# A change to a kernel

A Trainium2 kernel in Tile. Each change is traced through the code before it is run; then its result is given, and at the end why.

## The reference

~~~python
import numpy as np
import jax
import jax.numpy as jnp
def _softmax(x, axis=-1):
    return jax.nn.softmax(x, axis=axis)
def _gelu(x):
    return jax.nn.gelu(x, approximate=True)
def _silu(x):
    return jax.nn.silu(x)
def _sigmoid(x):
    return jax.nn.sigmoid(x)
def _layernorm(x, axis=-1, eps=1e-05):
    m = jnp.mean(x, axis=axis, keepdims=True)
    v = jnp.var(x, axis=axis, keepdims=True)
    return (x - m) / jnp.sqrt(v + eps)
def _scatter_add(tgt, idx, src, axis=0):
    return tgt.at[idx].add(src)
def _segment_sum(src, seg, n):
    return jax.ops.segment_sum(src, seg, n)
kernel_name = 'mk_seq_postln_d1_jaxref_r8_642313'
def setup_inputs(seed: int=0):
    np.random.seed(seed)
    _w = jnp.asarray
    def _L0_attn_setup():
        import jax, jax.numpy as jnp
        import numpy as np
        D_MODEL = 128
        NUM_HEADS = 16
        HEAD_DIM = D_MODEL // NUM_HEADS
        ALPHA = 1.0
        key = jax.random.key(seed)
        ks = jax.random.split(key, 9)
        B, T, D = (2, 256, D_MODEL)
        s = 1.0 / np.sqrt(D)
        inp = {'x': jax.random.normal(ks[0], (B, T, D), dtype=jnp.float32), 'Wq': jax.random.uniform(ks[1], (D, D), jnp.float32, -s, s), 'bq': jax.random.uniform(ks[2], (D,), jnp.float32, -s, s), 'Wk': jax.random.uniform(ks[3], (D, D), jnp.float32, -s, s), 'bk': jax.random.uniform(ks[4], (D,), jnp.float32, -s, s), 'Wv': jax.random.uniform(ks[5], (D, D), jnp.float32, -s, s), 'bv': jax.random.uniform(ks[6], (D,), jnp.float32, -s, s), 'Wo': jax.random.uniform(ks[7], (D, D), jnp.float32, -s, s), 'bo': jax.random.uniform(ks[8], (D,), jnp.float32, -s, s)}
        return inp
    _L0_attn_in = _L0_attn_setup()
    def _L0_ffn_setup():
        import jax, jax.numpy as jnp
        import numpy as np
        D_IN, D_HID = (128, 512)
        def _ternary(key, shape):
            return jax.random.randint(key, shape, -1, 2).astype(jnp.float32)
        def _tlin(x, w, s):
            return jnp.einsum('bsi,oi->bso', x, w) * s
        key = jax.random.key(seed)
        ks = jax.random.split(key, 12)
        inv = lambda fan: 1.0 / np.sqrt(fan).astype(np.float32)
        return {'x': jax.random.normal(ks[0], (4, 256, D_IN), dtype=jnp.float32), 'w1_w': _ternary(ks[1], (D_HID, D_IN)), 'w1_s': jax.random.uniform(ks[2], (D_HID,), dtype=jnp.float32) * inv(D_IN), 'w2_w': _ternary(ks[3], (D_HID, D_IN)), 'w2_s': jax.random.uniform(ks[4], (D_HID,), dtype=jnp.float32) * inv(D_IN), 'h1_w': _ternary(ks[5], (D_HID, D_HID)), 'h1_s': jax.random.uniform(ks[6], (D_HID,), dtype=jnp.float32) * inv(D_HID), 'h2_w': _ternary(ks[7], (D_HID, D_HID)), 'h2_s': jax.random.uniform(ks[8], (D_HID,), dtype=jnp.float32) * inv(D_HID), 'w3_w': _ternary(ks[9], (D_IN, D_HID)), 'w3_s': jax.random.uniform(ks[10], (D_IN,), dtype=jnp.float32) * inv(D_HID)}
    _L0_ffn_in = _L0_ffn_setup()
    _d = {'L0_attn_x': _L0_attn_in['x'], 'L0_attn_Wq': _L0_attn_in['Wq'], 'L0_attn_bq': _L0_attn_in['bq'], 'L0_attn_Wk': _L0_attn_in['Wk'], 'L0_attn_bk': _L0_attn_in['bk'], 'L0_attn_Wv': _L0_attn_in['Wv'], 'L0_attn_bv': _L0_attn_in['bv'], 'L0_attn_Wo': _L0_attn_in['Wo'], 'L0_attn_bo': _L0_attn_in['bo'], 'L0_ffn_w1_w': _L0_ffn_in['w1_w'], 'L0_ffn_w1_s': _L0_ffn_in['w1_s'], 'L0_ffn_w2_w': _L0_ffn_in['w2_w'], 'L0_ffn_w2_s': _L0_ffn_in['w2_s'], 'L0_ffn_h1_w': _L0_ffn_in['h1_w'], 'L0_ffn_h1_s': _L0_ffn_in['h1_s'], 'L0_ffn_h2_w': _L0_ffn_in['h2_w'], 'L0_ffn_h2_s': _L0_ffn_in['h2_s'], 'L0_ffn_w3_w': _L0_ffn_in['w3_w'], 'L0_ffn_w3_s': _L0_ffn_in['w3_s']}
    _x0 = _d['L0_attn_x']
    _d['L0_attn_x'] = jax.random.normal(jax.random.fold_in(jax.random.key(seed), 1), (32, 256, 128), dtype=_x0.dtype)
    del _x0
    return _d
def reference(L0_attn_x, L0_attn_Wq, L0_attn_bq, L0_attn_Wk, L0_attn_bk, L0_attn_Wv, L0_attn_bv, L0_attn_Wo, L0_attn_bo, L0_ffn_w1_w, L0_ffn_w1_s, L0_ffn_w2_w, L0_ffn_w2_s, L0_ffn_h1_w, L0_ffn_h1_s, L0_ffn_h2_w, L0_ffn_h2_s, L0_ffn_w3_w, L0_ffn_w3_s):
    def _L0_attn_ref(x, Wq, bq, Wk, bk, Wv, bv, Wo, bo):
        import jax, jax.numpy as jnp
        import numpy as np
        D_MODEL = 128
        NUM_HEADS = 16
        HEAD_DIM = D_MODEL // NUM_HEADS
        ALPHA = 1.0
        B, T, D = x.shape
        H, hd = (NUM_HEADS, HEAD_DIM)
        def split_heads(y):
            return y.reshape(B, T, H, hd).transpose(0, 2, 1, 3)
        Q = split_heads(x @ Wq.T + bq)
        K = split_heads(x @ Wk.T + bk)
        V = split_heads(x @ Wv.T + bv)
        scores = jnp.einsum('bhid,bhjd->bhij', Q, K) / jnp.sqrt(jnp.float32(hd))
        t = jnp.arange(T)
        delta = t[:, None] - t[None, :]
        causal_mask = delta < 0
        decay = jnp.where(causal_mask, 0.0, -delta.astype(jnp.float32) ** ALPHA)
        scores = jnp.where(causal_mask, -jnp.inf, scores) + decay
        attn = jax.nn.softmax(scores, axis=-1)
        out = jnp.einsum('bhij,bhjd->bhid', attn, V)
        out = out.transpose(0, 2, 1, 3).reshape(B, T, D)
        return out @ Wo.T + bo
    def _L0_ffn_ref(x, w1_w, w1_s, w2_w, w2_s, h1_w, h1_s, h2_w, h2_s, w3_w, w3_s):
        import jax, jax.numpy as jnp
        import numpy as np
        D_IN, D_HID = (128, 512)
        def _ternary(key, shape):
            return jax.random.randint(key, shape, -1, 2).astype(jnp.float32)
        def _tlin(x, w, s):
            return jnp.einsum('bsi,oi->bso', x, w) * s
        h = jax.nn.silu(_tlin(x, w1_w, w1_s)) * _tlin(x, w2_w, w2_s)
        h = jax.nn.gelu(_tlin(h, h1_w, h1_s), approximate=False)
        h = jax.nn.gelu(_tlin(h, h2_w, h2_s), approximate=False)
        return _tlin(h, w3_w, w3_s)
    x = L0_attn_x
    x = _layernorm(x + _L0_attn_ref(x, L0_attn_Wq, L0_attn_bq, L0_attn_Wk, L0_attn_bk, L0_attn_Wv, L0_attn_bv, L0_attn_Wo, L0_attn_bo), axis=-1)
    x = _layernorm(x + _L0_ffn_ref(x, L0_ffn_w1_w, L0_ffn_w1_s, L0_ffn_w2_w, L0_ffn_w2_s, L0_ffn_h1_w, L0_ffn_h1_s, L0_ffn_h2_w, L0_ffn_h2_s, L0_ffn_w3_w, L0_ffn_w3_s), axis=-1)
    return x
_drawn_inputs = setup_inputs
def setup_inputs(seed=0):
    import zlib
    import numpy as np
    out = dict(_drawn_inputs(seed))
    spreads = {}
    factors = {'L0_attn_bq': 8.0,
     'L0_attn_bk': 8.0,
     'L0_ffn_w1_w': 8.0,
     'L0_ffn_w1_s': 8.0,
     'L0_ffn_w2_w': 8.0,
     'L0_ffn_w2_s': 8.0,
     'L0_ffn_h1_w': 8.0,
     'L0_ffn_h1_s': 8.0,
     'L0_ffn_h2_w': 8.0,
     'L0_ffn_h2_s': 8.0,
     'L0_ffn_w3_w': 8.0,
     'L0_ffn_w3_s': 8.0}
    for name, (base, spread) in spreads.items():
        noise = np.random.default_rng([zlib.crc32(name.encode()), seed]).standard_normal(out[name].shape)
        drawn = base * np.exp(spread * noise) if base else spread * noise
        out[name] = jnp.asarray(drawn.astype(out[name].dtype))
    for name, factor in factors.items():
        out[name] = (out[name] * factor).astype(out[name].dtype)
    return out
~~~

## The kernel

This version passes the check below.

~~~python
from contextlib import ExitStack
import concourse.bass as bass
import concourse.tile as tile
from concourse import mybir
from concourse.masks import make_identity
from concourse._compat import with_exitstack
F32 = mybir.dt.float32
F32R = mybir.dt.float32r
BF16 = mybir.dt.bfloat16
AF = mybir.ActivationFunctionType
ALU = mybir.AluOpType
AX = mybir.AxisListType
PSUM = bass.MemoryType.PSUM
P = 128
B, T, D = 32, 256, 128
H, HD = 16, 8
W = 8
LATER, EXTRA, ROWS1, ROWS2 = 52, 60, 62, 64
G, C = 4, 4
HID = 512
KC = HID // P
NPAIR = B // 2
TOK = 2 * T
NT = TOK // P
BIG = -(2.0**100)
EPS = 1e-5
@with_exitstack
def tile_attn_ffn(
    ctx: ExitStack,
    tc: tile.TileContext,
    x: bass.AP,
    wqT: bass.AP,
    wkT: bass.AP,
    wvT: bass.AP,
    woT: bass.AP,
    bq: bass.AP,
    bk: bass.AP,
    bv: bass.AP,
    bo: bass.AP,
    w1T: bass.AP,
    w2T: bass.AP,
    h1T: bass.AP,
    h2T: bass.AP,
    w3T: bass.AP,
    s1: bass.AP,
    s2: bass.AP,
    sh1: bass.AP,
    sh2: bass.AP,
    s3: bass.AP,
    out: bass.AP,
):
    nc = tc.nc
    const = ctx.enter_context(tc.tile_pool(name="const", bufs=1))
    xv = x.rearrange("(n t p) d -> n p t d", t=NT, p=P)
    ov = out.rearrange("(n t p) d -> n p t d", t=NT, p=P)
    enter = ctx.enter_context
    xpool = enter(tc.tile_pool(name="xin", bufs=4))
    stats = enter(tc.tile_pool(name="stats", bufs=3))
    xtp = enter(tc.tile_pool(name="xtp", bufs=2))
    hlp = enter(tc.tile_pool(name="hlp", bufs=1))
    mp = enter(tc.tile_pool(name="mp", bufs=2))
    def load_x(n):
        t = xpool.tile([P, NT, D], F32, name=f"x_{n}", tag="x")
        nc.sync.dma_start(out=t, in_=xv[n])
        return t
    xs = {0: load_x(0)}
    ident = const.tile([P, P], F32, name="ident")
    make_identity(nc, ident)
    ident_b = const.tile([P, P], BF16, name="ident_b")
    nc.vector.tensor_copy(ident_b, ident)
    half = const.tile([P, NT], F32, name="half")
    nc.gpsimd.memset(half, -0.5)
    qs = [const.tile([P, W, TOK], F32R, name=f"qs{i}") for i in range(2)]
    ks = [const.tile([P, W, TOK], F32R, name=f"ks{i}") for i in range(2)]
    wq_sb = const.tile([P, D], F32, name="wq_sb")
    wk_sb = const.tile([P, D], F32, name="wk_sb")
    bq_sb = const.tile([P, 1], F32, name="bq_sb")
    bk_sb = const.tile([P, 1], F32, name="bk_sb")
    wv_sb = const.tile([P, D], F32, name="wv_sb")
    bv_sb = const.tile([P, D], F32, name="bv_sb")
    wo_sb = const.tile([P, D], F32, name="wo_sb")
    bo_sb = const.tile([P, D], F32, name="bo_sb")
    tri_q = const.tile([P, P], BF16, name="tri_q")
    sctx = ctx.enter_context(ExitStack())
    setup = sctx.enter_context(tc.tile_pool(name="setup", bufs=1))
    raws = []
    for src, nm in ((wqT, "q"), (wkT, "k")):
        raw = setup.tile([P, D], F32, name=f"raw{nm}")
        nc.scalar.dma_start(out=raw, in_=src)
        raws.append(raw)
    for dst, src in ((bq_sb, bq), (bk_sb, bk)):
        for p in range(2):
            nc.scalar.dma_start(
                out=dst[64 * p : 64 * p + 64, :],
                in_=src.rearrange("(f p) d e -> p d e f", p=2)[p],
            )
    nc.scalar.dma_start(out=wv_sb, in_=wvT)
    nc.scalar.dma_start(out=bv_sb, in_=bv.to_broadcast([P, D]))
    nc.scalar.dma_start(out=bo_sb, in_=bo.to_broadcast([P, D]))
    for a in range(G):
        nc.scalar.dma_start(
            out=wo_sb[C * HD * a : C * HD * (a + 1), :],
            in_=woT[:, :, a, :].rearrange("c d o -> (c d) o"),
        )
    for raw, dst in zip(raws, (wq_sb, wk_sb)):
        nc.vector.tensor_copy(
            dst.rearrange("i (p d g) -> i p d g", p=2, g=W),
            raw.rearrange("i (g p d) -> i p d g", p=2, g=W),
        )
    nc.vector.tensor_scalar(wq_sb, wq_sb, HD**-0.5, None, ALU.mult)
    nc.vector.tensor_scalar(bq_sb, bq_sb, HD**-0.5, None, ALU.mult)
    def numbers(rows, step, nm):
        t = setup.tile([rows, TOK], F32, name=nm)
        nc.gpsimd.iota(
            t, pattern=[[0, 2], [step, T]], base=0, channel_multiplier=0,
            allow_small_or_imprecise_dtypes=True,
        )
        return t
    qrows, krows = numbers(2 * W, -1, "minus_i"), numbers(4 * W, 1, "j")
    nc.gpsimd.affine_select(
        out=qrows, in_=qrows, pattern=[[0, TOK]], base=-W, channel_multiplier=1,
        compare_op=ALU.is_ge, fill=1.0,
    )
    nc.gpsimd.affine_select(
        out=krows, in_=krows, pattern=[[0, TOK]], base=W - 1, channel_multiplier=-1,
        compare_op=ALU.is_ge, fill=1.0,
    )
    def within(value, lo, hi, nm):
        t = setup.tile([W, TOK], F32, name=nm)
        nc.gpsimd.memset(t, value)
        nc.gpsimd.affine_select(
            out=t, in_=t, pattern=[[0, 2], [1, T]], base=-lo, channel_multiplier=0,
            compare_op=ALU.is_ge, fill=0.0,
        )
        nc.gpsimd.affine_select(
            out=t, in_=t, pattern=[[0, 2], [-1, T]], base=hi, channel_multiplier=0,
            compare_op=ALU.is_ge, fill=0.0,
        )
        return t
    early = [within(1.0, P * h, P * h + 63, f"early{h}") for h in range(2)]
    late = [within(BIG, P * h + 64, P * h + 127, f"late{h}") for h in range(2)]
    def stack_constants(i, eng):
        nc.vector.memset(qs[i].bitcast(F32), 0.0)
        nc.gpsimd.memset(ks[i].bitcast(F32), 0.0)
        for p in range(2):
            for dst, rows, k in ((qs[i], qrows, 2), (ks[i], krows, 4)):
                at = 64 * p + EXTRA
                nc.sync.dma_start(out=dst[at : at + k, :, :].bitcast(F32), in_=rows)
            for h in range(2):
                at = 64 * p + LATER + h
                for dst, row in ((qs[i], early[h]), (ks[i], late[h])):
                    eng.dma_start(out=dst[at : at + 1, :, :].bitcast(F32), in_=row)
    stack_constants(0, nc.scalar)
    zero = setup.tile([P, P], F32, name="zero")
    nc.gpsimd.memset(zero, 0.0)
    tr = setup.tile([P, P], F32, name="tr")
    nc.gpsimd.affine_select(
        out=tr, in_=zero, pattern=[[-1, P]], base=0, channel_multiplier=1,
        compare_op=ALU.is_ge, fill=BIG,
    )
    nc.vector.tensor_copy(tri_q, tr)
    vaug = []
    for i in range(2):
        t = const.tile([P, NT, H, 32], F32, name=f"vaug{i}")
        nc.gpsimd.memset(t, 0.0)
        nc.gpsimd.memset(t[:, :, :, HD : HD + 1], 1.0)
        vaug.append(t)
    w1_sb = const.tile([P, HID], F32, name="w1_sb")
    w2_sb = const.tile([P, HID], F32, name="w2_sb")
    h1_sb = const.tile([P, KC, HID], F32, name="h1_sb")
    h2_sb = const.tile([P, KC, HID], F32, name="h2_sb")
    w3_sb = const.tile([P, KC, D], F32, name="w3_sb")
    s3_sb = const.tile([P, D], F32, name="s3_sb")
    sc = {}
    nc.gpsimd.dma_start(out=w1_sb, in_=w1T)
    nc.gpsimd.dma_start(out=w2_sb, in_=w2T)
    for nm, src in (("s1", s1), ("s2", s2), ("sh1", sh1), ("sh2", sh2)):
        sc[nm] = const.tile([P, KC], F32, name=nm)
        nc.gpsimd.dma_start(out=sc[nm], in_=src)
    nc.gpsimd.dma_start(out=s3_sb, in_=s3.to_broadcast([P, D]))
    nc.gpsimd.dma_start(out=h1_sb, in_=h1T.rearrange("(k p) o -> p k o", p=P))
    nc.gpsimd.dma_start(out=h2_sb, in_=h2T.rearrange("(k p) o -> p k o", p=P))
    nc.gpsimd.dma_start(out=w3_sb, in_=w3T.rearrange("(k p) o -> p k o", p=P))
    for k in range(KC):
        nc.gpsimd.tensor_tensor(w3_sb[:, k, :], w3_sb[:, k, :], s3_sb, ALU.mult)
    def layernorm(y, dst, nm):
        st = stats.tile([P, NT, 6], F32, name=f"st{nm}", tag="st")
        mv = stats.tile([P, NT, 2], F32, name=f"mv{nm}", tag="mv")
        rs = stats.tile([P, NT], F32, name=f"rs{nm}", tag="rs")
        for t in range(NT):
            nc.vector.bn_stats(st[:, t, :], y[:, t, :])
        for t in range(NT):
            nc.vector.bn_aggr(mv[:, t, :], st[:, t, :])
        nc.vector.tensor_scalar(rs, mv[:, :, 1], EPS, None, ALU.add)
        nc.gpsimd.tensor_tensor(rs, rs, half, ALU.pow)
        for t in range(NT):
            nc.vector.tensor_scalar(
                dst[:, t, :], y[:, t, :], mv[:, t, 0:1], rs[:, t : t + 1], ALU.subtract, ALU.mult
            )
    ps_s1 = enter(tc.tile_pool(name="ps_s1", bufs=1, space=PSUM))
    ps_s2 = enter(tc.tile_pool(name="ps_s2", bufs=1, space=PSUM))
    ps_w = enter(tc.tile_pool(name="ps_w", bufs=4, space=PSUM))
    def work(nm):
        return ps_w.tile([P, 512], F32, name=nm, tag="work")
    pin = tc.keep_in_program_order
    def mm(*args, **kw):
        return pin(nc.tensor.matmul(*args, **kw))
    def transpose(*args):
        return pin(nc.tensor.transpose(*args))
    def act(*args, **kw):
        return pin(nc.scalar.activation(*args, **kw))
    def act_copy(*args):
        return pin(nc.scalar.copy(*args))
    pairs = {}
    def halves(n, ps, bias, nm):
        hi = hlp.tile([P, TOK], F32R, name=f"{nm}hi_{n}", tag=f"{nm}hi")
        act(hi, ps, AF.Identity, bias=bias)
        lo = hlp.tile([P, TOK], F32R, name=f"{nm}lo_{n}", tag=f"{nm}lo")
        nc.vector.scalar_tensor_tensor(
            lo, ps, bias, hi.bitcast(F32), ALU.add, ALU.subtract
        )
        return hi, lo
    def stack(n):
        for nm, order in (("q", (0, 0, 1, 1)), ("k", (0, 1, 0, 1))):
            for r, part in enumerate(order):
                nc.sync.dma_start(
                    out=pairs[n][nm][r::W, :, :].bitcast(F32),
                    in_=pairs[n][nm + "s"][part].bitcast(F32),
                )
    def project(n):
        xn = xs[n]
        if n + 1 < NPAIR:
            xs[n + 1] = load_x(n + 1)
        pt = work(f"pxT_{n}")
        for t in range(NT):
            transpose(pt[:, t * P : (t + 1) * P], xn[:, t, :], ident)
        xT = xtp.tile([P, TOK], F32, name=f"xT_{n}", tag="xT")
        nc.vector.tensor_copy(xT, pt)
        for t in range(NT):
            nc.gpsimd.tensor_tensor(xn[:, t, :], xn[:, t, :], bo_sb, ALU.add)
        yield
        pq = work(f"pq_{n}")
        mm(pq, lhsT=wq_sb, rhs=xT, start=True, stop=True)
        q = halves(n, pq, bq_sb, "q")
        yield
        pk = work(f"pk_{n}")
        mm(pk, lhsT=wk_sb, rhs=xT, start=True, stop=True)
        k = halves(n, pk, bk_sb, "k")
        m = mp.tile([P, 2, 2, H], F32, name=f"m_{n}", tag="m")
        pairs[n] = dict(
            q=qs[n % 2], k=ks[n % 2], qs=q, ks=k, m=m, xT=xT, xb=xs.pop(n)
        )
    def project_values(n):
        xT, v = pairs[n]["xT"], vaug[n % 2]
        pairs[n]["v"] = v
        pv = work(f"pv_{n}")
        for t in range(NT):
            mm(
                pv[:, t * D : (t + 1) * D], lhsT=xT[:, t * P : (t + 1) * P], rhs=wv_sb,
                start=True, stop=True,
            )
        for t in range(NT):
            nc.vector.tensor_tensor(
                v[:, t, :, 0:HD],
                pv[:, t * D : (t + 1) * D].rearrange("p (h d) -> p h d", d=HD),
                bv_sb.rearrange("p (h d) -> p h d", d=HD),
                ALU.add,
            )
    def mask(s, width):
        mm(
            s, lhsT=ident_b, rhs=tri_q.unsqueeze(1).to_broadcast([P, width, P]),
            start=False, stop=True,
        )
    def row_maxima(n, i):
        q, k, m = (pairs[n][w] for w in "qkm")
        mv = m.rearrange("i b c (p g) -> i p g b c", p=2)
        a, part = divmod(i, 3)
        if part < 2:
            g = 2 * a + part
            s = ps_s1.tile([P, 2, 2, T], F32, name=f"s1_{n}_{g}", tag="s1")
            for b in range(2):
                for p in range(2):
                    rows = slice(64 * p, 64 * p + ROWS1)
                    mm(
                        s[:, p, b, :], lhsT=q[rows, g, b * T + P : (b + 1) * T],
                        rhs=k[rows, g, b * T : (b + 1) * T], start=(b == 0), stop=False,
                    )
            for p in range(2):
                mask(s[:, p, :, P:T], 2)
            nc.vector.tensor_reduce(mv[:, :, g, :, 1], s, AX.X, ALU.max, negate=True)
            return
        s = ps_s1.tile([P, 2, 2, 2, P], F32, name=f"s1_{n}_{a}d", tag="s1")
        for h in range(2):
            for b in range(2):
                for p in range(2):
                    rows = slice(64 * p, 64 * p + ROWS1)
                    i0 = b * T
                    mm(
                        s[:, p, h, b, :], lhsT=q[rows, 2 * a + h, i0 : i0 + P],
                        rhs=k[rows, 2 * a + h, i0 : i0 + P],
                        start=(h == 0 and b == 0), stop=False,
                    )
        for p in range(2):
            mask(s[:, p].rearrange("i h b j -> i (h b) j"), 4)
        nc.vector.tensor_reduce(
            mv[:, :, 2 * a : 2 * a + 2, :, 0], s, AX.X, ALU.max, negate=True
        )
    def maxima_to_rows(n):
        q, m = pairs[n]["q"], pairs[n]["m"]
        pm = work(f"pm_{n}")
        for t in range(NT):
            transpose(pm[0:H, t * P : (t + 1) * P], m[:, t // 2, t % 2, :], ident)
        hi = mp.tile([H, TOK], F32R, name=f"mhi_{n}", tag="mhi")
        act_copy(hi, pm[0:H, :])
        lo = mp.tile([H, TOK], F32R, name=f"mlo_{n}", tag="mlo")
        nc.vector.tensor_tensor(lo, pm[0:H, :], hi.bitcast(F32), ALU.subtract)
        for p in range(2):
            for r, part in enumerate((hi, lo)):
                at = 64 * p + ROWS1 + r
                nc.sync.dma_start(
                    out=q[at : at + 1, :, :].bitcast(F32),
                    in_=part[W * p : W * (p + 1), :].bitcast(F32),
                )
    def weigh(n, i):
        q, k = (pairs[n][w] for w in "qk")
        a, part = divmod(i, 3)
        es = pairs[n].setdefault(("e", a), [])
        if part < 2:
            g = 2 * a + part
            s = ps_s2.tile([P, 2, 2, T], F32, name=f"s2_{n}_{g}", tag="s2")
            for b in range(2):
                for p in range(2):
                    rows = slice(64 * p, 64 * p + ROWS2)
                    mm(
                        s[:, p, b, :], lhsT=k[rows, g, b * T : b * T + P],
                        rhs=q[rows, g, b * T : (b + 1) * T], start=(b == 0), stop=(b == 1),
                    )
            e = ep.tile([P, 2, 2, T], F32, name=f"e_{n}_{g}", tag="e")
            on_diagonal = e[:, :, :, 0:P].rearrange("j p b i -> j (p b) i")
        else:
            s = ps_s2.tile([P, 2, 2, 2, P], F32, name=f"s2_{n}_{a}d", tag="s2")
            for h in range(2):
                for b in range(2):
                    for p in range(2):
                        rows = slice(64 * p, 64 * p + ROWS2)
                        j0 = b * T + P
                        mm(
                            s[:, p, h, b, :], lhsT=k[rows, 2 * a + h, j0 : j0 + P],
                            rhs=q[rows, 2 * a + h, j0 : j0 + P],
                            start=(h == 0 and b == 0), stop=(h == 1 and b == 1),
                        )
            e = ep.tile([P, 2, 2, 2, P], F32, name=f"e_{n}_{a}d", tag="e")
            on_diagonal = e.rearrange("j p h b i -> j (p h b) i")
        act(e, s, AF.Exp)
        nc.gpsimd.affine_select(
            out=on_diagonal, in_=on_diagonal, pattern=[[0, on_diagonal.shape[1]], [1, P]],
            base=0, channel_multiplier=-1, compare_op=ALU.is_ge, fill=0.0,
        )
        es.append(e)
    def outputs(n, a):
        v = pairs[n]["v"]
        *first, second = pairs[n][("e", a)]
        pa = work(f"pa_{n}_{a}").rearrange("c (b i) -> c b i", b=2)
        for b in range(2):
            for jc in range(2):
                for c in range(C):
                    h, p = c // 2, c % 2
                    mm(
                        pa[32 * c : 32 * (c + 1), b, jc * P :],
                        lhsT=v[:, 2 * b + jc, C * a + c, :],
                        rhs=second[:, p, h, b, :] if jc else first[h][:, p, b, :],
                        start=(jc == 0), stop=(jc == 1), tile_position=(0, 32 * c),
                    )
            if b == 0:
                yield
        oT = op.tile([P, TOK], F32, name=f"oT_{n}_{a}", tag="oT")
        act_copy(oT, pa.rearrange("c b i -> c (b i)"))
        yield
        if a == 0:
            pairs[n]["on"] = op.tile([P, NT, D], F32, name=f"on_{n}", tag="on", bufs=1)
        on = pairs[n]["on"]
        po = work(f"pt_{n}_{a}").rearrange("i (t c d) -> i t c d", t=NT, c=C)
        for t in range(NT):
            transpose(po[:, t].rearrange("i c d -> i (c d)"), oT[:, t * P : (t + 1) * P], ident)
        rec = mp.tile([P, NT, C, 1], F32, name=f"rec_{n}_{a}", tag="rec")
        nc.vector.reciprocal(rec, po[:, :, :, HD : HD + 1])
        nc.vector.tensor_tensor(
            on[:, :, C * HD * a : C * HD * (a + 1)].rearrange("i t (c d) -> i t c d", d=HD),
            po[:, :, :, 0:HD], rec.to_broadcast([P, NT, C, HD]), ALU.mult,
        )
    def finish(n):
        on = pairs[n]["on"]
        pt = work(f"pon_{n}")
        for t in range(NT):
            transpose(pt[:, t * P : (t + 1) * P], on[:, t, :], ident)
        onT = op.tile([P, TOK], F32, name=f"onT_{n}", tag="onT", bufs=1)
        nc.vector.tensor_copy(onT, pt)
        yield
        po = work(f"po_{n}")
        for t in range(NT):
            mm(
                po[:, t * D : (t + 1) * D], lhsT=onT[:, t * P : (t + 1) * P], rhs=wo_sb,
                start=True, stop=True,
            )
        y = yp.tile([P, NT, D], F32, name=f"y_{n}", tag="y")
        nc.vector.tensor_tensor(
            y, po.rearrange("p (t d) -> p t d", d=D), pairs[n]["xb"], ALU.add
        )
        x1 = x1p.tile([P, NT, D], F32, name=f"x1_{n}", tag="x1")
        layernorm(y, x1, f"a_{n}")
        pairs[n] = dict(x1=x1)
    def turn(n):
        pt = work(f"px1T_{n}")
        for t in range(NT):
            transpose(pt[:, t * P : (t + 1) * P], pairs[n]["x1"][:, t, :], ident)
        x1T = xtp.tile([P, TOK], F32, name=f"x1T_{n}", tag="x1T")
        nc.vector.tensor_copy(x1T, pt)
        pairs[n]["x1T"] = x1T
    def feed(n):
        x1T = pairs[n]["x1T"]
        h0 = hp.tile([P, KC, TOK], F32, name=f"h0_{n}", tag="even")
        for o in range(KC):
            cols = slice(o * P, (o + 1) * P)
            pa = work(f"pw1_{n}_{o}")
            mm(pa, lhsT=w1_sb[:, cols], rhs=x1T, start=True, stop=True)
            pb = work(f"pw2_{n}_{o}")
            mm(pb, lhsT=w2_sb[:, cols], rhs=x1T, start=True, stop=True)
            sg = gp.tile([P, TOK], F32, name=f"sg_{n}_{o}", tag="sg")
            act(sg, pa, AF.Silu, scale=sc["s1"][:, o : o + 1])
            nc.vector.scalar_tensor_tensor(
                h0[:, o, :], pb, sc["s2"][:, o : o + 1], sg, ALU.mult, ALU.mult
            )
            yield
        h = h0
        for w, s, nm in ((h1_sb, sc["sh1"], "odd"), (h2_sb, sc["sh2"], "even")):
            got = hp.tile([P, KC, TOK], F32, name=f"h{nm}_{n}", tag=nm)
            for o in range(KC):
                ph = work(f"p{nm}_{n}_{o}")
                for k in range(KC):
                    mm(
                        ph, lhsT=w[:, k, o * P : (o + 1) * P], rhs=h[:, k, :],
                        start=(k == 0), stop=(k == KC - 1),
                    )
                act(got[:, o, :], ph, AF.Gelu, scale=s[:, o : o + 1])
                yield
            h = got
        po = work(f"pw3_{n}").rearrange("p (t d) -> p t d", d=D)
        for t in range(NT):
            for k in range(KC):
                mm(
                    po[:, t, :], lhsT=h[:, k, t * P : (t + 1) * P], rhs=w3_sb[:, k, :],
                    start=(k == 0), stop=(k == KC - 1),
                )
        pairs[n]["po"] = po
    def settle(n):
        y = yp.tile([P, NT, D], F32, name=f"y2_{n}", tag="y")
        nc.vector.tensor_tensor(y, pairs[n]["po"], pairs[n]["x1"], ALU.add)
        z = yp.tile([P, NT, D], F32, name=f"z_{n}", tag="z")
        layernorm(y, z, f"f_{n}")
        nc.sync.dma_start(out=ov[n], in_=z)
        del pairs[n]
    def run(gen):
        for _ in gen:
            pass
    for n in range(2):
        if n:
            stack_constants(1, nc.sync)
        run(project(n))
        stack(n)
        project_values(n)
    sctx.close()
    ep = enter(tc.tile_pool(name="ep", bufs=6))
    op = enter(tc.tile_pool(name="op", bufs=2))
    yp = enter(tc.tile_pool(name="yp", bufs=2))
    x1p = enter(tc.tile_pool(name="x1p", bufs=3))
    gp = enter(tc.tile_pool(name="gp", bufs=2))
    hp = enter(tc.tile_pool(name="hp", bufs=1))
    for i in range(3 * G):
        row_maxima(0, i)
    maxima_to_rows(0)
    for n in range(NPAIR):
        side = iter(())
        ahead = project(n + 2) if n + 2 < NPAIR else iter(())
        for i in range(3 * G):
            weigh(n, i)
            if n + 1 < NPAIR:
                row_maxima(n + 1, i)
            next(side, None)
            if n and i == 8:
                turn(n - 1)
            if n > 1 and i == 1:
                settle(n - 2)
            if i in (5, 7, 9):
                next(ahead, None)
            if i % 3 == 2:
                run(side)
                side = outputs(n, i // 3)
        run(ahead)
        if n + 2 < NPAIR:
            stack(n + 2)
        def rest():
            yield from side
            yield
            if n + 1 < NPAIR:
                maxima_to_rows(n + 1)
                yield
            if n + 2 < NPAIR:
                project_values(n + 2)
                yield
            yield from finish(n)
        due = rest()
        for _ in feed(n - 1) if n else ():
            next(due, None)
        run(due)
    settle(NPAIR - 2)
    turn(NPAIR - 1)
    run(feed(NPAIR - 1))
    settle(NPAIR - 1)
def kernel(**inputs):
    import numpy as np
    import concourse.bacc as bacc
    from concourse.bass_utils import run_bass_kernel_spmd as run
    a = {k.split("_", 1)[1]: np.asarray(v) for k, v in inputs.items()}
    def heads(w):
        w = w.reshape(G, C, HD, *w.shape[1:])
        return w.transpose(1, 2, 0, *range(3, w.ndim))
    def scale(s):
        return s.reshape(KC, P).T
    ins = {
        "x": a["attn_x"].reshape(B * T, D),
        "wqT": a["attn_Wq"].T,
        "wkT": a["attn_Wk"].T,
        "wvT": a["attn_Wv"].T,
        "woT": heads(a["attn_Wo"].T),
        "bq": heads(a["attn_bq"]),
        "bk": heads(a["attn_bk"]),
        "bv": a["attn_bv"].reshape(1, D),
        "bo": a["attn_bo"].reshape(1, D),
        "w1T": a["ffn_w1_w"].T,
        "w2T": a["ffn_w2_w"].T,
        "h1T": a["ffn_h1_w"].T,
        "h2T": a["ffn_h2_w"].T,
        "w3T": a["ffn_w3_w"].T,
        "s1": scale(a["ffn_w1_s"]),
        "s2": scale(a["ffn_w2_s"]),
        "sh1": scale(a["ffn_h1_s"]),
        "sh2": scale(a["ffn_h2_s"]),
        "s3": a["ffn_w3_s"].reshape(1, D),
    }
    nc = bacc.Bacc("TRN2", target_bir_lowering=False, num_devices=1)
    arrays, args = {}, []
    for name, v in ins.items():
        v = np.ascontiguousarray(v)
        arrays[f"in_{name}_dram"] = v
        args.append(
            nc.dram_tensor(
                f"in_{name}_dram", v.shape, mybir.dt.from_np(v.dtype), kind="ExternalInput"
            ).ap()
        )
    args.append(nc.dram_tensor("out_dram", (B * T, D), F32, kind="ExternalOutput").ap())
    with tile.TileContext(nc) as tc:
        tile_attn_ffn(tc, *args)
    r = run(nc, [arrays], core_ids=[0])
    return r.results[0]["out_dram"].reshape(B, T, D)
~~~

## The check

Each version is built for the chip and then run in the instruction-level simulator with its race detector on. The run must end, and the outputs must be finite and agree with the reference within bounds. A version can fail by a data race, a semaphore race, a deadlock, NaN or inf, wrong values, a read of memory that it has not written, or a refusal by the build. The simulator fills memory that was never written with NaN and refuses most reads of bytes that still belong to an earlier tile. Tile gives a tile its slot at its first write; tiles of one tag take their slots in the order in which the code first writes them, while other ready work may be reordered; a deadlock over slots is found when the kernel is built. The race detector takes semaphore waits and drains, with what follows from them, as order. Queue order serves between TensorE's matmuls and transposes, except in the row-tile case below; on another engine it does not order a compute instruction's write after an earlier compute instruction's read, whatever the distance. It also counts as data races, when nothing orders them, two engines on one PSUM bank and 32-partition quadrant, reads included; two matmuls from different row tiles of one tiling mode into one bank and quadrant; and two Pool instructions in which different Q7 cores both read or both write the same 16 partitions, the cores being counted from each operand's start partition. A wait on an engine's compute instruction covers its earlier compute instructions. Most reads of SBUF or PSUM bytes last written under another tensor's name are refused, padding included.

## Change 1, to the kernel above

~~~diff
--- before.py
+++ after.py
@@ -24,6 +24,12 @@
 NT = TOK // P
 BIG = -(2.0**100)
 EPS = 1e-5
+class InOrder:
+    def __init__(self, tc, engine):
+        self.tc, self.engine = tc, engine
+    def __getattr__(self, name):
+        call = getattr(self.engine, name)
+        return lambda *args, **kw: self.tc.keep_in_program_order(call(*args, **kw))
 @with_exitstack
 def tile_attn_ffn(
     ctx: ExitStack,
@@ -50,6 +56,7 @@
     out: bass.AP,
 ):
     nc = tc.nc
+    pe, vec, act, sp = (InOrder(tc, e) for e in (nc.tensor, nc.vector, nc.scalar, nc.sync))
     const = ctx.enter_context(tc.tile_pool(name="const", bufs=1))
     xv = x.rearrange("(n t p) d -> n p t d", t=NT, p=P)
     ov = out.rearrange("(n t p) d -> n p t d", t=NT, p=P)
@@ -61,17 +68,20 @@
     mp = enter(tc.tile_pool(name="mp", bufs=2))
     def load_x(n):
         t = xpool.tile([P, NT, D], F32, name=f"x_{n}", tag="x")
-        nc.sync.dma_start(out=t, in_=xv[n])
+        sp.dma_start(out=t, in_=xv[n])
         return t
     xs = {0: load_x(0)}
     ident = const.tile([P, P], F32, name="ident")
     make_identity(nc, ident)
     ident_b = const.tile([P, P], BF16, name="ident_b")
-    nc.vector.tensor_copy(ident_b, ident)
+    vec.tensor_copy(ident_b, ident)
     half = const.tile([P, NT], F32, name="half")
     nc.gpsimd.memset(half, -0.5)
+    nothing = const.tile([P, 1], F32, name="nothing")
+    nc.gpsimd.memset(nothing, 0.0)
     qs = [const.tile([P, W, TOK], F32R, name=f"qs{i}") for i in range(2)]
     ks = [const.tile([P, W, TOK], F32R, name=f"ks{i}") for i in range(2)]
+    vec.memset(qs[0].bitcast(F32), 0.0)
     wq_sb = const.tile([P, D], F32, name="wq_sb")
     wk_sb = const.tile([P, D], F32, name="wk_sb")
     bq_sb = const.tile([P, 1], F32, name="bq_sb")
@@ -86,29 +96,29 @@
     raws = []
     for src, nm in ((wqT, "q"), (wkT, "k")):
         raw = setup.tile([P, D], F32, name=f"raw{nm}")
-        nc.scalar.dma_start(out=raw, in_=src)
+        act.dma_start(out=raw, in_=src)
         raws.append(raw)
     for dst, src in ((bq_sb, bq), (bk_sb, bk)):
         for p in range(2):
-            nc.scalar.dma_start(
+            act.dma_start(
                 out=dst[64 * p : 64 * p + 64, :],
                 in_=src.rearrange("(f p) d e -> p d e f", p=2)[p],
             )
-    nc.scalar.dma_start(out=wv_sb, in_=wvT)
-    nc.scalar.dma_start(out=bv_sb, in_=bv.to_broadcast([P, D]))
-    nc.scalar.dma_start(out=bo_sb, in_=bo.to_broadcast([P, D]))
+    act.dma_start(out=wv_sb, in_=wvT)
+    act.dma_start(out=bv_sb, in_=bv.to_broadcast([P, D]))
+    act.dma_start(out=bo_sb, in_=bo.to_broadcast([P, D]))
     for a in range(G):
-        nc.scalar.dma_start(
+        act.dma_start(
             out=wo_sb[C * HD * a : C * HD * (a + 1), :],
             in_=woT[:, :, a, :].rearrange("c d o -> (c d) o"),
         )
     for raw, dst in zip(raws, (wq_sb, wk_sb)):
-        nc.vector.tensor_copy(
+        vec.tensor_copy(
             dst.rearrange("i (p d g) -> i p d g", p=2, g=W),
             raw.rearrange("i (g p d) -> i p d g", p=2, g=W),
         )
-    nc.vector.tensor_scalar(wq_sb, wq_sb, HD**-0.5, None, ALU.mult)
-    nc.vector.tensor_scalar(bq_sb, bq_sb, HD**-0.5, None, ALU.mult)
+    vec.tensor_scalar(wq_sb, wq_sb, HD**-0.5, None, ALU.mult)
+    vec.tensor_scalar(bq_sb, bq_sb, HD**-0.5, None, ALU.mult)
     def numbers(rows, step, nm):
         t = setup.tile([rows, TOK], F32, name=nm)
         nc.gpsimd.iota(
@@ -139,18 +149,14 @@
         return t
     early = [within(1.0, P * h, P * h + 63, f"early{h}") for h in range(2)]
     late = [within(BIG, P * h + 64, P * h + 127, f"late{h}") for h in range(2)]
-    def stack_constants(i, eng):
-        nc.vector.memset(qs[i].bitcast(F32), 0.0)
-        nc.gpsimd.memset(ks[i].bitcast(F32), 0.0)
+    def stack_constants(dst, rows, each, eng):
         for p in range(2):
-            for dst, rows, k in ((qs[i], qrows, 2), (ks[i], krows, 4)):
-                at = 64 * p + EXTRA
-                nc.sync.dma_start(out=dst[at : at + k, :, :].bitcast(F32), in_=rows)
+            at = 64 * p + EXTRA
+            eng.dma_start(out=dst[at : at + rows.shape[0] // W, :, :].bitcast(F32), in_=rows)
             for h in range(2):
                 at = 64 * p + LATER + h
-                for dst, row in ((qs[i], early[h]), (ks[i], late[h])):
-                    eng.dma_start(out=dst[at : at + 1, :, :].bitcast(F32), in_=row)
-    stack_constants(0, nc.scalar)
+                eng.dma_start(out=dst[at : at + 1, :, :].bitcast(F32), in_=each[h])
+    stack_constants(qs[0], qrows, early, sp)
     zero = setup.tile([P, P], F32, name="zero")
     nc.gpsimd.memset(zero, 0.0)
     tr = setup.tile([P, P], F32, name="tr")
@@ -158,7 +164,7 @@
         out=tr, in_=zero, pattern=[[-1, P]], base=0, channel_multiplier=1,
         compare_op=ALU.is_ge, fill=BIG,
     )
-    nc.vector.tensor_copy(tri_q, tr)
+    vec.tensor_copy(tri_q, tr)
     vaug = []
     for i in range(2):
         t = const.tile([P, NT, H, 32], F32, name=f"vaug{i}")
@@ -188,13 +194,13 @@
         mv = stats.tile([P, NT, 2], F32, name=f"mv{nm}", tag="mv")
         rs = stats.tile([P, NT], F32, name=f"rs{nm}", tag="rs")
         for t in range(NT):
-            nc.vector.bn_stats(st[:, t, :], y[:, t, :])
-        for t in range(NT):
-            nc.vector.bn_aggr(mv[:, t, :], st[:, t, :])
-        nc.vector.tensor_scalar(rs, mv[:, :, 1], EPS, None, ALU.add)
+            vec.bn_stats(st[:, t, :], y[:, t, :])
+        for t in range(NT):
+            vec.bn_aggr(mv[:, t, :], st[:, t, :])
+        vec.tensor_scalar(rs, mv[:, :, 1], EPS, None, ALU.add)
         nc.gpsimd.tensor_tensor(rs, rs, half, ALU.pow)
         for t in range(NT):
-            nc.vector.tensor_scalar(
+            vec.tensor_scalar(
                 dst[:, t, :], y[:, t, :], mv[:, t, 0:1], rs[:, t : t + 1], ALU.subtract, ALU.mult
             )
     ps_s1 = enter(tc.tile_pool(name="ps_s1", bufs=1, space=PSUM))
@@ -202,28 +208,21 @@
     ps_w = enter(tc.tile_pool(name="ps_w", bufs=4, space=PSUM))
     def work(nm):
         return ps_w.tile([P, 512], F32, name=nm, tag="work")
-    pin = tc.keep_in_program_order
-    def mm(*args, **kw):
-        return pin(nc.tensor.matmul(*args, **kw))
-    def transpose(*args):
-        return pin(nc.tensor.transpose(*args))
-    def act(*args, **kw):
-        return pin(nc.scalar.activation(*args, **kw))
-    def act_copy(*args):
-        return pin(nc.scalar.copy(*args))
     pairs = {}
+    def prepare(func):
+        act.activation(nothing, nothing, func)
     def halves(n, ps, bias, nm):
         hi = hlp.tile([P, TOK], F32R, name=f"{nm}hi_{n}", tag=f"{nm}hi")
-        act(hi, ps, AF.Identity, bias=bias)
+        act.activation(hi, ps, AF.Identity, bias=bias)
         lo = hlp.tile([P, TOK], F32R, name=f"{nm}lo_{n}", tag=f"{nm}lo")
-        nc.vector.scalar_tensor_tensor(
+        vec.scalar_tensor_tensor(
             lo, ps, bias, hi.bitcast(F32), ALU.add, ALU.subtract
         )
         return hi, lo
     def stack(n):
         for nm, order in (("q", (0, 0, 1, 1)), ("k", (0, 1, 0, 1))):
             for r, part in enumerate(order):
-                nc.sync.dma_start(
+                sp.dma_start(
                     out=pairs[n][nm][r::W, :, :].bitcast(F32),
                     in_=pairs[n][nm + "s"][part].bitcast(F32),
                 )
@@ -233,18 +232,18 @@
             xs[n + 1] = load_x(n + 1)
         pt = work(f"pxT_{n}")
         for t in range(NT):
-            transpose(pt[:, t * P : (t + 1) * P], xn[:, t, :], ident)
+            pe.transpose(pt[:, t * P : (t + 1) * P], xn[:, t, :], ident)
         xT = xtp.tile([P, TOK], F32, name=f"xT_{n}", tag="xT")
-        nc.vector.tensor_copy(xT, pt)
+        vec.tensor_copy(xT, pt)
         for t in range(NT):
             nc.gpsimd.tensor_tensor(xn[:, t, :], xn[:, t, :], bo_sb, ALU.add)
         yield
         pq = work(f"pq_{n}")
-        mm(pq, lhsT=wq_sb, rhs=xT, start=True, stop=True)
+        pe.matmul(pq, lhsT=wq_sb, rhs=xT, start=True, stop=True)
         q = halves(n, pq, bq_sb, "q")
         yield
         pk = work(f"pk_{n}")
-        mm(pk, lhsT=wk_sb, rhs=xT, start=True, stop=True)
+        pe.matmul(pk, lhsT=wk_sb, rhs=xT, start=True, stop=True)
         k = halves(n, pk, bk_sb, "k")
         m = mp.tile([P, 2, 2, H], F32, name=f"m_{n}", tag="m")
         pairs[n] = dict(
@@ -255,69 +254,69 @@
         pairs[n]["v"] = v
         pv = work(f"pv_{n}")
         for t in range(NT):
-            mm(
+            pe.matmul(
                 pv[:, t * D : (t + 1) * D], lhsT=xT[:, t * P : (t + 1) * P], rhs=wv_sb,
                 start=True, stop=True,
             )
         for t in range(NT):
-            nc.vector.tensor_tensor(
+            vec.tensor_tensor(
                 v[:, t, :, 0:HD],
                 pv[:, t * D : (t + 1) * D].rearrange("p (h d) -> p h d", d=HD),
                 bv_sb.rearrange("p (h d) -> p h d", d=HD),
                 ALU.add,
             )
     def mask(s, width):
-        mm(
+        pe.matmul(
             s, lhsT=ident_b, rhs=tri_q.unsqueeze(1).to_broadcast([P, width, P]),
             start=False, stop=True,
         )
-    def row_maxima(n, i):
+    def row_maxima(n, i, pool, tag):
         q, k, m = (pairs[n][w] for w in "qkm")
         mv = m.rearrange("i b c (p g) -> i p g b c", p=2)
         a, part = divmod(i, 3)
         if part < 2:
             g = 2 * a + part
-            s = ps_s1.tile([P, 2, 2, T], F32, name=f"s1_{n}_{g}", tag="s1")
+            s = pool.tile([P, 2, 2, T], F32, name=f"s1_{n}_{g}", tag=tag)
             for b in range(2):
                 for p in range(2):
                     rows = slice(64 * p, 64 * p + ROWS1)
-                    mm(
+                    pe.matmul(
                         s[:, p, b, :], lhsT=q[rows, g, b * T + P : (b + 1) * T],
                         rhs=k[rows, g, b * T : (b + 1) * T], start=(b == 0), stop=False,
                     )
             for p in range(2):
                 mask(s[:, p, :, P:T], 2)
-            nc.vector.tensor_reduce(mv[:, :, g, :, 1], s, AX.X, ALU.max, negate=True)
+            vec.tensor_reduce(mv[:, :, g, :, 1], s, AX.X, ALU.max, negate=True)
             return
-        s = ps_s1.tile([P, 2, 2, 2, P], F32, name=f"s1_{n}_{a}d", tag="s1")
+        s = pool.tile([P, 2, 2, 2, P], F32, name=f"s1_{n}_{a}d", tag=tag)
         for h in range(2):
             for b in range(2):
                 for p in range(2):
                     rows = slice(64 * p, 64 * p + ROWS1)
                     i0 = b * T
-                    mm(
+                    pe.matmul(
                         s[:, p, h, b, :], lhsT=q[rows, 2 * a + h, i0 : i0 + P],
                         rhs=k[rows, 2 * a + h, i0 : i0 + P],
                         start=(h == 0 and b == 0), stop=False,
                     )
         for p in range(2):
             mask(s[:, p].rearrange("i h b j -> i (h b) j"), 4)
-        nc.vector.tensor_reduce(
+        vec.tensor_reduce(
             mv[:, :, 2 * a : 2 * a + 2, :, 0], s, AX.X, ALU.max, negate=True
         )
     def maxima_to_rows(n):
         q, m = pairs[n]["q"], pairs[n]["m"]
         pm = work(f"pm_{n}")
         for t in range(NT):
-            transpose(pm[0:H, t * P : (t + 1) * P], m[:, t // 2, t % 2, :], ident)
+            pe.transpose(pm[0:H, t * P : (t + 1) * P], m[:, t // 2, t % 2, :], ident)
         hi = mp.tile([H, TOK], F32R, name=f"mhi_{n}", tag="mhi")
-        act_copy(hi, pm[0:H, :])
+        act.copy(hi, pm[0:H, :])
         lo = mp.tile([H, TOK], F32R, name=f"mlo_{n}", tag="mlo")
-        nc.vector.tensor_tensor(lo, pm[0:H, :], hi.bitcast(F32), ALU.subtract)
+        vec.tensor_tensor(lo, pm[0:H, :], hi.bitcast(F32), ALU.subtract)
         for p in range(2):
             for r, part in enumerate((hi, lo)):
                 at = 64 * p + ROWS1 + r
-                nc.sync.dma_start(
+                sp.dma_start(
                     out=q[at : at + 1, :, :].bitcast(F32),
                     in_=part[W * p : W * (p + 1), :].bitcast(F32),
                 )
@@ -331,7 +330,7 @@
             for b in range(2):
                 for p in range(2):
                     rows = slice(64 * p, 64 * p + ROWS2)
-                    mm(
+                    pe.matmul(
                         s[:, p, b, :], lhsT=k[rows, g, b * T : b * T + P],
                         rhs=q[rows, g, b * T : (b + 1) * T], start=(b == 0), stop=(b == 1),
                     )
@@ -344,14 +343,14 @@
                     for p in range(2):
                         rows = slice(64 * p, 64 * p + ROWS2)
                         j0 = b * T + P
-                        mm(
+                        pe.matmul(
                             s[:, p, h, b, :], lhsT=k[rows, 2 * a + h, j0 : j0 + P],
                             rhs=q[rows, 2 * a + h, j0 : j0 + P],
                             start=(h == 0 and b == 0), stop=(h == 1 and b == 1),
                         )
             e = ep.tile([P, 2, 2, 2, P], F32, name=f"e_{n}_{a}d", tag="e")
             on_diagonal = e.rearrange("j p h b i -> j (p h b) i")
-        act(e, s, AF.Exp)
+        act.activation(e, s, AF.Exp)
         nc.gpsimd.affine_select(
             out=on_diagonal, in_=on_diagonal, pattern=[[0, on_diagonal.shape[1]], [1, P]],
             base=0, channel_multiplier=-1, compare_op=ALU.is_ge, fill=0.0,
@@ -365,7 +364,7 @@
             for jc in range(2):
                 for c in range(C):
                     h, p = c // 2, c % 2
-                    mm(
+                    pe.matmul(
                         pa[32 * c : 32 * (c + 1), b, jc * P :],
                         lhsT=v[:, 2 * b + jc, C * a + c, :],
                         rhs=second[:, p, h, b, :] if jc else first[h][:, p, b, :],
@@ -374,17 +373,17 @@
             if b == 0:
                 yield
         oT = op.tile([P, TOK], F32, name=f"oT_{n}_{a}", tag="oT")
-        act_copy(oT, pa.rearrange("c b i -> c (b i)"))
+        act.copy(oT, pa.rearrange("c b i -> c (b i)"))
         yield
         if a == 0:
             pairs[n]["on"] = op.tile([P, NT, D], F32, name=f"on_{n}", tag="on", bufs=1)
         on = pairs[n]["on"]
         po = work(f"pt_{n}_{a}").rearrange("i (t c d) -> i t c d", t=NT, c=C)
         for t in range(NT):
-            transpose(po[:, t].rearrange("i c d -> i (c d)"), oT[:, t * P : (t + 1) * P], ident)
+            pe.transpose(po[:, t].rearrange("i c d -> i (c d)"), oT[:, t * P : (t + 1) * P], ident)
         rec = mp.tile([P, NT, C, 1], F32, name=f"rec_{n}_{a}", tag="rec")
-        nc.vector.reciprocal(rec, po[:, :, :, HD : HD + 1])
-        nc.vector.tensor_tensor(
+        vec.reciprocal(rec, po[:, :, :, HD : HD + 1])
+        vec.tensor_tensor(
             on[:, :, C * HD * a : C * HD * (a + 1)].rearrange("i t (c d) -> i t c d", d=HD),
             po[:, :, :, 0:HD], rec.to_broadcast([P, NT, C, HD]), ALU.mult,
         )
@@ -392,18 +391,18 @@
         on = pairs[n]["on"]
         pt = work(f"pon_{n}")
         for t in range(NT):
-            transpose(pt[:, t * P : (t + 1) * P], on[:, t, :], ident)
+            pe.transpose(pt[:, t * P : (t + 1) * P], on[:, t, :], ident)
         onT = op.tile([P, TOK], F32, name=f"onT_{n}", tag="onT", bufs=1)
-        nc.vector.tensor_copy(onT, pt)
+        vec.tensor_copy(onT, pt)
         yield
         po = work(f"po_{n}")
         for t in range(NT):
-            mm(
+            pe.matmul(
                 po[:, t * D : (t + 1) * D], lhsT=onT[:, t * P : (t + 1) * P], rhs=wo_sb,
                 start=True, stop=True,
             )
         y = yp.tile([P, NT, D], F32, name=f"y_{n}", tag="y")
-        nc.vector.tensor_tensor(
+        vec.tensor_tensor(
             y, po.rearrange("p (t d) -> p t d", d=D), pairs[n]["xb"], ALU.add
         )
         x1 = x1p.tile([P, NT, D], F32, name=f"x1_{n}", tag="x1")
@@ -412,9 +411,9 @@
     def turn(n):
         pt = work(f"px1T_{n}")
         for t in range(NT):
-            transpose(pt[:, t * P : (t + 1) * P], pairs[n]["x1"][:, t, :], ident)
+            pe.transpose(pt[:, t * P : (t + 1) * P], pairs[n]["x1"][:, t, :], ident)
         x1T = xtp.tile([P, TOK], F32, name=f"x1T_{n}", tag="x1T")
-        nc.vector.tensor_copy(x1T, pt)
+        vec.tensor_copy(x1T, pt)
         pairs[n]["x1T"] = x1T
     def feed(n):
         x1T = pairs[n]["x1T"]
@@ -422,50 +421,60 @@
         for o in range(KC):
             cols = slice(o * P, (o + 1) * P)
             pa = work(f"pw1_{n}_{o}")
-            mm(pa, lhsT=w1_sb[:, cols], rhs=x1T, start=True, stop=True)
+            pe.matmul(pa, lhsT=w1_sb[:, cols], rhs=x1T, start=True, stop=True)
             pb = work(f"pw2_{n}_{o}")
-            mm(pb, lhsT=w2_sb[:, cols], rhs=x1T, start=True, stop=True)
+            pe.matmul(pb, lhsT=w2_sb[:, cols], rhs=x1T, start=True, stop=True)
             sg = gp.tile([P, TOK], F32, name=f"sg_{n}_{o}", tag="sg")
-            act(sg, pa, AF.Silu, scale=sc["s1"][:, o : o + 1])
-            nc.vector.scalar_tensor_tensor(
+            act.activation(sg, pa, AF.Silu, scale=sc["s1"][:, o : o + 1])
+            vec.scalar_tensor_tensor(
                 h0[:, o, :], pb, sc["s2"][:, o : o + 1], sg, ALU.mult, ALU.mult
             )
             yield
+        prepare(AF.Gelu)
         h = h0
         for w, s, nm in ((h1_sb, sc["sh1"], "odd"), (h2_sb, sc["sh2"], "even")):
             got = hp.tile([P, KC, TOK], F32, name=f"h{nm}_{n}", tag=nm)
             for o in range(KC):
                 ph = work(f"p{nm}_{n}_{o}")
                 for k in range(KC):
-                    mm(
+                    pe.matmul(
                         ph, lhsT=w[:, k, o * P : (o + 1) * P], rhs=h[:, k, :],
                         start=(k == 0), stop=(k == KC - 1),
                     )
-                act(got[:, o, :], ph, AF.Gelu, scale=s[:, o : o + 1])
+                act.activation(got[:, o, :], ph, AF.Gelu, scale=s[:, o : o + 1])
                 yield
             h = got
+        prepare(AF.Exp)
         po = work(f"pw3_{n}").rearrange("p (t d) -> p t d", d=D)
         for t in range(NT):
             for k in range(KC):
-                mm(
+                pe.matmul(
                     po[:, t, :], lhsT=h[:, k, t * P : (t + 1) * P], rhs=w3_sb[:, k, :],
                     start=(k == 0), stop=(k == KC - 1),
                 )
         pairs[n]["po"] = po
     def settle(n):
         y = yp.tile([P, NT, D], F32, name=f"y2_{n}", tag="y")
-        nc.vector.tensor_tensor(y, pairs[n]["po"], pairs[n]["x1"], ALU.add)
+        vec.tensor_tensor(y, pairs[n]["po"], pairs[n]["x1"], ALU.add)
         z = yp.tile([P, NT, D], F32, name=f"z_{n}", tag="z")
         layernorm(y, z, f"f_{n}")
-        nc.sync.dma_start(out=ov[n], in_=z)
+        sp.dma_start(out=ov[n], in_=z)
         del pairs[n]
     def run(gen):
         for _ in gen:
             pass
     for n in range(2):
         if n:
-            stack_constants(1, nc.sync)
-        run(project(n))
+            vec.memset(qs[1].bitcast(F32), 0.0)
+            vec.memset(ks[1].bitcast(F32), 0.0)
+            stack_constants(qs[1], qrows, early, sp)
+            stack_constants(ks[1], krows, late, sp)
+        ahead = project(n)
+        next(ahead)
+        if n == 0:
+            vec.memset(ks[0].bitcast(F32), 0.0)
+            stack_constants(ks[0], krows, late, nc.gpsimd)
+        run(ahead)
         stack(n)
         project_values(n)
     sctx.close()
@@ -476,7 +485,7 @@
     gp = enter(tc.tile_pool(name="gp", bufs=2))
     hp = enter(tc.tile_pool(name="hp", bufs=1))
     for i in range(3 * G):
-        row_maxima(0, i)
+        row_maxima(0, i, *((ps_s1, "s1"), (ps_s2, "s2"))[i % 2])
     maxima_to_rows(0)
     for n in range(NPAIR):
         side = iter(())
@@ -484,7 +493,7 @@
         for i in range(3 * G):
             weigh(n, i)
             if n + 1 < NPAIR:
-                row_maxima(n + 1, i)
+                row_maxima(n + 1, i, ps_s1, "s1")
             next(side, None)
             if n and i == 8:
                 turn(n - 1)
@@ -508,6 +517,8 @@
                 project_values(n + 2)
                 yield
             yield from finish(n)
+        if n:
+            prepare(AF.Silu)
         due = rest()
         for _ in feed(n - 1) if n else ():
             next(due, None)
~~~

### Trace

1. The hunks in order.
- New class `InOrder` wraps every call in `tc.keep_in_program_order`.
- `pe, vec, act, sp` wrap four engines; `nc.gpsimd` stays unpinned.
- `load_x` and the `ident_b` copy are pinned. New const tile `nothing` [128,1] with a Pool memset. The `qs[0]` memset moves up, on VectorE.
- Setup DMAs (ACT queue) and weight copies are pinned.
- `stack_constants(dst, rows, each, eng)` loses its memsets; the row count becomes `rows.shape[0] // W`.
- `tri_q` copy and `layernorm` are pinned.
- `mm`, `transpose`, `act`, `act_copy` are replaced; new `prepare(func)`.
- `row_maxima` takes `pool, tag`.
- `weigh`, `outputs`, `finish`, `turn`, `settle`: renames, which newly pin their VectorE and SP calls.
- `feed`: `prepare(AF.Gelu)`, `prepare(AF.Exp)`.
- Prologue: memsets of `qs[1]`, `ks[1]`, `ks[0]` on VectorE; `ks[0]` constants from the GpSimd queue.
- The first `row_maxima` loop alternates tags `s1`, `s2`.
- Main loop: `prepare(AF.Silu)` when `n > 0`.

2. Row counts. `qrows` has 2·8 = 16 partitions, so 16 // 8 = 2 rows. `krows` has 32, so 4 rows. These equal the old `k` values 2 and 4. Destinations: q partitions 60–61 and 124–125, k partitions 60–63 and 124–127, `LATER` rows 52, 53, 116, 117. Pairing: `qs` with `qrows, early`, `ks` with `krows, late`, in all four calls.

3. Is every `qs`/`ks` tile zeroed before its partial writes?
- `qs[0]`: memset, then `stack_constants(qs[0], ...)`, then `stack(0)`.
- `ks[0]`: `vec.memset(ks[0]...)` after `next(ahead)`, then constants, then `run(ahead)` and `stack(0)`. The first segment of `project(0)` touches `x`, `ident`, `pxT_0`, `xT_0`, `bo_sb` only, so nothing reads `ks[0]` earlier.
- `qs[1]`, `ks[1]`: two memsets, then constants, under `if n:`.
`stack` writes `[r::W]` for r = 0..3; the partitions that `stack`, the constants and `maxima_to_rows` leave over among the 62 or 64 contracted rows hold the memset's zeros. All four tiles are fully written under their own names.

4. The GpSimd-queue DMAs into `ks[0]`. Source and destination are both F32, the destination through `.bitcast(F32)`, so no cast. They read `krows` and `late[h]`, written by Pool instructions, and write bytes that VectorE zeroed. Both are tile dependencies for which Tile places waits; the queue does not order these DMAs after the Pool and VectorE instructions. `sctx.close()` comes after the loop, so the `setup` tiles are alive. The removed `nc.gpsimd.memset(ks[i])` carried the zero-before-constants edge, now carried by the VectorE memset.

5. `prepare`. `act.activation(nothing, nothing, func)` reads [128,1] fp32 in SBUF, written by `nc.gpsimd.memset(nothing, 0.0)`. Values: the first call is at n = 1, Silu(0) = 0; Gelu(0) = 0; Exp(0) = 1. At n = 2: Silu(1) = 0.731, Gelu = 0.561, Exp = 1.75. Does it grow? n = 3: Silu(1.75) = 1.49, Gelu = 1.39, Exp = 4.01. n = 4: Silu = 3.94, Gelu = 3.94, Exp = 51.5. n = 5: Silu(51.5) = 51.5, Gelu = 51.5, Exp(51.5) ≈ 2.3e22. n = 6: Silu and Gelu keep 2.3e22, and Exp(2.3e22) exceeds the fp32 range: +inf. The tile is updated in place and no line resets it; the only memset is in setup. With `NPAIR` = 16 the loop reaches n = 6. So `prepare(AF.Exp)` in `feed(5)` writes inf into `nothing`.

6. What follows the inf. At n = 7 `prepare(AF.Silu)` reads inf: inf·sigmoid(inf) = inf, Gelu(inf) is inf or NaN, and the Trainium skill ("ScalarE: Activation LUTs") gives exp of +Inf as +Inf and of NaN as NaN. The value stays non-finite to the last `feed(15)`. `nothing` is read by no other instruction, so `out` does not receive it. The non-finite value arises on the way, in an ACTIVATE's output and then as an ACTIVATE's input, some thirty times. Ordering of the in-place chain: successive `prepare` calls read what the previous one wrote, a tracked dependency on one tile, with waited ACT instructions between them.

7. PSUM in the first loop. `row_maxima(0, i)` uses `s1` for even i, `s2` for odd i. Both shapes are 1024 fp32 = 2 banks, the same as `weigh`'s `s2` tiles, so the total stays 2 + 2 + 4 = 8 banks. `p` selects the bank (512 columns each), so row tiles 0 and 64 write different banks. In each bank the first matmul has `start=True` (b = 0, or h = 0 and b = 0), later ones overwrite cleared columns, and `mask` adds. i = 1 goes to `s2`, i = 2 waits for the reduce of i = 0, i = 11 is the last on `s2`; `weigh(0, 0)` then waits for that reduce, which precedes it in program order.

8. Can pinning four engines deadlock on slots? A cycle needs a tile whose release lies later in program order than an allocation waiting for it.
- `work` (4 slots): `pw3_{n-1}` lives from the end of `feed(n-1)` to `settle` at i = 1 of the next trip. `rest()` has at most about seven yields against 12 in `feed`, so it ends earlier; `weigh` and `row_maxima` use no `work` tile. Three slots would remain anyway. In `feed`, `pw1`, `pw2` and one tile of `rest()` make three.
- `x` (4): at `project(n+2)` the live tiles are n, n+1, n+2 and the load of n+3; x_{n-1} was released in `finish(n-1)`.
- `xT` (2): xT_{n+2} is released by `project_values(n+2)` in the same trip.
- `m` (2): m_{n+1} is first written at i = 0 of trip n, m_n was read in trip n−1.
- `x1` (3): x1_n is written after `settle(n-2)`; two live.
- `e` (6): group a's three are read until i = 3a+4, by when two new ones are written; five.
- `even` (1): `got` waits for the odd layer's matmuls, all earlier.
- `qhi` etc. (1): released by `stack` in the previous trip.
Every release precedes its waiter. Unpinned Pool work depends only on earlier instructions, with the same dependencies as dataflow gives.

9. WAR on `qs[n % 2]`. `stack(n + 2)` follows the twelve `weigh(n, i)` in program order; its position is unchanged and Tile tracks the reads.

10. Space. `nothing` adds one padded small tile; no other SBUF tile is new.

11. Weighing. Initialisation, banks, slots and ordering close (steps 2–4, 7–9). The one fault is certain on every schedule: the in-place chain in `prepare` runs 0, 1, 1.75, 4.0, 51.5, 2.3e22 and overflows at the sixth `prepare(AF.Exp)`. The outputs themselves would stay right, so a pass is possible only if a non-finite value in a dead tile goes unremarked. The forecast is a failure by inf on the way, about six pairs into the run.

Verdict before the run: it produces NaN or inf (chance of passing: 14 in 100).

### Result

The version produced NaN or inf.

~~~text
NonfiniteError: dt.float32@nothing_84_set:[[1, 128], [1, 1]]_acted has 128 nonfinite elements, 100%
~~~

## Trying a fix

Steps 5 and 6 of the trace found this fault. The message's `nothing` is the [128, 1] tile that `prepare` rewrites in place, and its 128 nonfinite elements are one per partition, the whole tile. The repair tried here keeps each call's input at the zero of the Pool memset, so the result needs a tile of its own.

~~~diff
--- before.py
+++ after.py
@@ -80,4 +80,5 @@
     nothing = const.tile([P, 1], F32, name="nothing")
     nc.gpsimd.memset(nothing, 0.0)
+    prepared = const.tile([P, 1], F32, name="prepared")
     qs = [const.tile([P, W, TOK], F32R, name=f"qs{i}") for i in range(2)]
     ks = [const.tile([P, W, TOK], F32R, name=f"ks{i}") for i in range(2)]
@@ -211,5 +212,5 @@
     pairs = {}
     def prepare(func):
-        act.activation(nothing, nothing, func)
+        act.activation(prepared, nothing, func)
     def halves(n, ps, bias, nm):
         hi = hlp.tile([P, TOK], F32R, name=f"{nm}hi_{n}", tag=f"{nm}hi")
~~~

`nothing` now stays 0, so every `prepare` writes 0 for Silu and Gelu or 1 for Exp, with no growth over 16 pairs. `prepared` is fully written by each call and never read; successive writes come from one engine and are tracked by Tile. It adds one small padded tile to `const`. The remaining risks are SBUF space and a second fault that the inf hid, such as an ordering fault late in the run; both look small. Chance of passing: 88 in 100.

The patched version passed the check.

The run confirms that the feedback was the only fault the check meets in this change: with input and result in separate tiles, all 16 pairs run through. It was not run on a chip. The patch cures the fault at its source, adds no wait on purpose and keeps every `prepare` call; its price is one small `const` tile. A tile of its own was not the only way, as the try put it: setting `nothing` back to 0 before each call would also keep every input at zero. No other activation in the kernel feeds itself from one trip to the next.

## Why change 1 failed

The deciding rule comes from the message: the simulator stops at a non-finite activation result even in a tile that feeds no output. The kernel before the change had no `prepare`, so no value was carried from one call into the next.

On a chip (not run) the code settles the data side: only `prepare` reads the scratch value, so `out` never receives it. The Trainium skill ("ScalarE: Activation LUTs") treats infinite and NaN inputs as ordinary special results, so only the checker objects.

The trace in hindsight. Step 5 decided it. Its later figures, repeated in step 11, are slightly low: the chain runs 4.03, about 52.2 and about 5e22, not 4.01, 51.5 and 2.3e22, and the overflow falls on the same call. The result settles the doubt left in step 11: a non-finite value in a tile that no output depends on does stop the run. Step 8's slot count holds, as a slot deadlock is found at build. The patched version keeps the memsets, constant DMAs and tag alternation of steps 2–4 and 7 and passes, which bears those steps and step 9 out. Step 6's later inf and NaN calls were not run, since the simulator stopped at the first.

To carry over. When a change adds a dummy activation that reads and writes the same scratch tile inside a loop, iterate its value by hand over every trip; a chain that includes Exp and has no reset can overflow fp32 even from 0.
